# A change to a kernel

A Trainium2 kernel in raw Bass. Each change is traced through the code before it is run; then its result is given, and at the end why.

## The inputs

From the reference program:

~~~python
kernel_name = 'mk_lm_tower_d1_tok_ids1024_r4_e086c0'
~~~

The reference program's inputs, by name, type and shape:

~~~text
x: int32 [4, 2048]
L0_tok_emb_0: float32 [5000, 256]
L0_tok_proj_0: float32 [256, 256]
L0_tok_emb_1: float32 [5000, 64]
L0_tok_proj_1: float32 [256, 64]
L0_tok_emb_2: float32 [15000, 16]
L0_tok_proj_2: float32 [256, 16]
L0_tok_emb_3: float32 [7000, 4]
L0_tok_proj_3: float32 [256, 4]
L0_attn_Wq: float32 [256, 256]
L0_attn_Wk: float32 [256, 256]
L0_attn_Wv: float32 [256, 256]
L0_attn_Wo: float32 [256, 256]
L0_attn_fmq_w: float32 [32, 32]
L0_attn_fmq_b: float32 [32]
L0_attn_fmk_w: float32 [32, 32]
L0_attn_fmk_b: float32 [32]
L0_attn_rms_w: float32 [32]
L0_ffn_router_prob: float32 [4, 512, 4]
L0_ffn_norm_w: float32 [256]
L0_ffn_norm_b: float32 [256]
L0_ffn_q_w: float32 [256, 256]
L0_ffn_q_b: float32 [256]
L0_ffn_k_w: float32 [256, 256]
L0_ffn_k_b: float32 [256]
L0_ffn_v_w: float32 [256, 256]
L0_ffn_v_b: float32 [256]
L0_ffn_o_w: float32 [256, 256]
L0_ffn_o_b: float32 [256]
~~~

## The kernel

This version passes the check below. Parts that the changes do not touch are left out, as marked.

~~~python
import concourse.bass as bass
from concourse import mybir
from contextlib import ExitStack
import numpy as np
F32 = mybir.dt.float32
F32R = mybir.dt.float32r
I32 = mybir.dt.int32
ALU = mybir.AluOpType
ACT = mybir.ActivationFunctionType
AX = mybir.AxisListType
P = 128
B, T, D, H, E = 4, 2048, 256, 8, 4
DH = D // H
KD = D // P
NB = T // E
TB = NB // P
CUT = [0, 5000, 10000, 25000, 32000]
DE = [256, 64, 16, 4]
ECOL = [0, 256, 320, 336, 340]
TAIL = ECOL[4] - 256
EPS = 1e-5
QSCALE = float(2 * DH) ** -0.5
# ... lines 23 to 26 left out
class Chain:
    def __init__(self, eng, sem, base=0):
        self.eng, self.sem, self.base, self.k = eng, sem, base, 0
    def link(self, ins):
        self.k += 1
        ins.then_inc(self.sem, 1)
        self.eng.wait_ge(self.sem, self.base + self.k)
def rsqrt(dve, chain, out, v, half):
    chain.link(dve.tensor_scalar(out.bitcast(I32), v.bitcast(I32), -0.5, float(0x5F3759DF),
                                 ALU.mult, ALU.add))
    for step in range(3):
        chain.link(dve.tensor_tensor(half, v, out, ALU.mult))
        chain.link(dve.scalar_tensor_tensor(half, half, -0.5, out, ALU.mult, ALU.mult))
        chain.link(dve.scalar_tensor_tensor(out, half, 1.5, out, ALU.add, ALU.mult))
# ... lines 41 to 44 left out
def token_stage(nc, a, scr):
    ctx = ExitStack()
    with ctx:
        def sb(name, shape, dt=F32):
            return ctx.enter_context(nc.sbuf_tensor(name, shape, dt))
        sems = {}
        def sem(name):
            if name not in sems:
                sems[name] = ctx.enter_context(nc.semaphore("s1_" + name))
            return sems[name]
        bank = [ctx.enter_context(nc.psum_tensor(f"tb{i}", [P, 512], F32)) for i in range(8)]
        ident = sb("ident", [P, P])
        mask = sb("mask", [P, 4, P])
        bq_feat = sb("bq_feat", [P, 1])
        bk_feat = sb("bk_feat", [P, 1])
        fq_b = sb("fq_b", [P, KD])
        fk_b = sb("fk_b", [P, KD])
        fv_b = sb("fv_b", [P, D])
        nw = sb("nw", [P, KD])
        nb = sb("nb", [P, KD])
        index = sb("index", [P, 4, B * T // P], I32)
        member = sb("member", [P, 4, B * T // P])
        s_proj = [sb(f"s_proj{i}", [P, 3, D], F32R) for i in range(2)]
        s_wq = [sb(f"s_wq{i}", [P, KD, 2 * D], F32R) for i in range(2)]
        s_wk = [sb(f"s_wk{i}", [P, KD, 2 * D], F32R) for i in range(2)]
# ... lines 70 to 80 stand in the diff
            fm_q = tmp("fm_q", [P, 4, 2, DH])
            fm_k = tmp("fm_k", [P, 4, 2, DH])
            rms_col = tmp("rms_col", [P, 1])
            wv_t = tmp("wv_t", [P, KD, D])
            wo_t = tmp("wo_t", [P, KD, D])
            wo_s = tmp("wo_s", [P, KD, D])
# ... lines 87 to 127 stand in the diff
                    pool.memset(mask[:, :, :], 1.0).then_inc(sem("const"), 1)
                    pool.wait_ge(sem("const"), 2)
                    pool.affine_select(out=ident[:, :], in_=ident[:, :], compare_op=ALU.not_equal, fill=1.0,
                                       base=0, pattern=[[-1, P]], channel_multiplier=1).then_inc(sem("const"), 1)
# ... lines 132 to 175 stand in the diff
                                      fm_q[:, :, :, :].rearrange("p a b c -> p (a b c)"), start=True, stop=True)
                            last = pe.matmul(bank[2 * k + 1][:, j * 256:j * 256 + 256],
                                             wk_rows[:, j, k * P:k * P + P],
# ... lines 179 to 186 stand in the diff
        both = sb("both", [P, 3, TB])
        mean = sb("mean", [P, TB])
        veps = sb("veps", [P, TB])
        scale, shift = ({k: sb(f"{n}_{k}", [P, TB]) for k in ("x1", "x2", "xn")} for n in ("scale", "shift"))
        x1 = sb("x1", [P, TB, D])
        x1_t = [sb(f"x1_t{i}", [P, KD, NB], F32R) for i in range(2)]
        feat_q = sb("feat_q", [P, 2, PAIRS, NB])
        feat_k = sb("feat_k", [P, 2, PAIRS, NB])
        v_sb = sb("v_sb", [P, 2, TB, D])
# ... lines 196 to 198 left out
        o_sb = sb("o_sb", [P, TB, D])
        o_sq = sb("o_sq", [P, D])
        ss = sb("ss", [P, TB * H])
        rrms = sb("rrms", [P, TB * H])
        o_n = sb("o_n", [P, TB, D])
        o_nt = [sb(f"o_nt{i}", [P, KD, NB], F32R) for i in range(2)]
        h1 = sb("h1", [P, TB, D])
        x2 = sb("x2", [P, TB, D])
        resid = sb("resid", [P, TB, D])
        xn = sb("xn", [P, TB, D])
        xn_f = sb("xn_f", [P, KD, NB])
        xn_t = [sb(f"xn_t{i}", [P, KD, NB], F32R) for i in range(2)]
        newton = sb("newton", [P, TB * H])
        hi = sb("hi", [P, 4, NB], F32R)
        lo = sb("lo", [P, 4, NB], F32R)
        v2 = sb("v2", [P, TB, D])
        BLOCKS = B * E
# ... lines 216 to 222 left out
                for u in (2, 3):
                    run(BLOCKS - E + u, BLOCKS // E - 1, u)
            return all_turns
        def place(t, u):
            return t + u // E, u % E
        def is_last(n):
            return isinstance(n, int) and n == BLOCKS - 1
        FRONT_LINKS, LINKS, OLD_LINKS, LAST_LINKS = 14, 62, 29, 48
# ... lines 231 to 244 stand in the diff
                        .then_inc(sem("resid_ready"), 1)
                def turn(n, t, u):
# ... lines 247 to 256 stand in the diff
            @block.sync
            def _(sp):
                def turn(n, t, u):
                    b, e = place(t, u)
                    cols = slice(e * NB, e * NB + NB)
                    sp.wait_ge(sem("resid_ready"), n + 1)
                    sp.dma_start(scr["resid"][bass.ds(n, 1)].rearrange("a p t d -> (a p) t d"),
                                 resid[:, :, :]).then_inc(sem("resid_stored"), 16)
                    for j in range(4):
                        row = 4 * b + 2 * (j % 2) + j // 2
                        sp.wait_ge(sem("hi_ready"), 4 * n + j + 1)
                        sp.dma_start(scr["hi"][bass.ds(row, 1), :, cols].rearrange("a p c -> (a p) c"),
                                     hi[:, j, :].bitcast(F32)).then_inc(sem("hi_stored"), 16)
                        sp.wait_ge(sem("lo_ready"), 4 * n + j + 1)
                        sp.dma_start(scr["lo"][bass.ds(row, 1), :, cols].rearrange("a p c -> (a p) c"),
                                     lo[:, j, :].bitcast(F32)).then_inc(sem("lo_stored"), 16)
                    sp.wait_ge(sem("v2_ready"), n + 1)
                    for k in range(KD):
                        sp.dma_start(scr["v"][bass.ds(8 * b + 4 * k + e, 1)].rearrange("a p t d -> (a p) t d"),
                                     v2[:, :, k * P:k * P + P]).then_inc(sem("v2_stored"), 16)
                turns(turn)(sp)
                sp.wait_ge(sem("resid_stored"), 16 * 4 * B)
                sp.wait_ge(sem("hi_stored"), 64 * 4 * B)
                sp.wait_ge(sem("lo_stored"), 64 * 4 * B)
                sp.wait_ge(sem("v2_stored"), 32 * 4 * B)
            @block.tensor
            def _(pe):
                def front_a(f, par, first):
# ... lines 285 to 288 left out
                    for k in range(3):
                        w = P if k < 2 else TAIL
                        for tile in range(TB):
                            mm = pe.transpose(bank[k][0:w, tile * P:tile * P + P],
                                              emb[:, par, tile, k * P:k * P + w], ident[:, :])
                        mm.then_inc(sem("emb_t_done"), 1)
                def front_b(f):
                    pe.wait_ge(sem("emb_t_ready"), f + 1)
                    for tile in range(TB):
                        out = bank[tile // 2][:, (tile % 2) * D:(tile % 2) * D + D]
                        for k in range(3):
                            w = P if k < 2 else TAIL
                            mm = split_product(pe, out, [x[0:w, k, tile * P:tile * P + P] for x in emb_t],
                                               [x[0:w, k, :] for x in s_proj], k == 0, k == 2)
                        if tile % 2:
                            mm.then_inc(sem("h_done"), 1)
                def front_c(f):
# ... lines 306 to 309 left out
                    for k in range(KD):
                        for tile in range(TB):
# ... lines 312 to 314 left out
                def front_d(f, part):
                    if part == "queries":
                        pe.wait_ge(sem("x1_t_ready"), f + 1)
                    for j in {"queries": range(PAIRS), "keys": range(PAIRS, 2 * PAIRS), "values": ()}[part]:
                        if j >= 3:
                            pe.wait_ge(sem("exp_done"), 8 * f + j - 2)
                        w = s_wq if j < PAIRS else s_wk
                        cols = slice(j % PAIRS * P, j % PAIRS * P + P)
# ... lines 323 to 326 left out
                    for half in range(2) if part == "values" else ():
                        pe.wait_ge(sem("exp_done"), 8 * f + 6 + half)
                        for tile in (2 * half, 2 * half + 1):
                            out = bank[(8 + half) % 3][:, (tile % 2) * D:(tile % 2) * D + D]
                            for k in range(KD):
                                mm = split_product(pe, out, [x[:, k, tile * P:tile * P + P] for x in x1_t],
                                                   [x[:, k, :] for x in s_wv], k == 0, k == KD - 1)
                        mm.then_inc(sem("v_done"), 1)
                def chunk_scores(n, e, c):
                    par = e % 2
# ... lines 337 to 341 left out
                    cols = slice(c * P, c * P + P)
                    for pair in range(PAIRS):
                        mm = pe.transpose(bank[3][:, pair * P:pair * P + P], feat_k[:, par, pair, cols],
                                          ident[:, :])
                    mm.then_inc(sem("k_tok_done"), 1)
                    for h in range(H):
                        r = slice(64 * (h % 2), 64 * (h % 2) + 64)
                        mm = pe.matmul(bank[4 + h % 2][:, (h // 2) * P:(h // 2) * P + P],
                                       feat_k[r, par, h // 2, cols], feat_q[r, par, h // 2, cols],
# ... lines 351 to 353 left out
                def chunk_outputs(n, b, e, c):
                    par = e % 2
# ... lines 356 to 476 left out
            def _(act):
                def normalize(n, name, out, src):
                    act.wait_ge(sem(name + "_stats"), n + 1)
                    for tile in range(TB):
                        ins = act.activation(out[:, tile, :], src[:, tile, :], ACT.Identity,
                                             scale=scale[name][:, tile:tile + 1],
                                             bias=shift[name][:, tile:tile + 1])
                    ins.then_inc(sem(name + "_ready"), 1)
                def front_a(f):
                    for k in range(3):
                        w = P if k < 2 else TAIL
                        act.wait_ge(sem("emb_t_done"), 3 * f + k + 1)
                        act.copy(emb_t[0][0:w, k, :], bank[k][0:w, :]).then_inc(sem("emb_t_rounded"), 1)
                def front_b(f, par):
                    for half in range(2):
                        act.wait_ge(sem("h_done"), 2 * f + half + 1)
                        act.mul(h_sb[:, par, 2 * half:2 * half + 2, :].rearrange("p a b -> p (a b)"),
                                bank[half][:, :], float(D) ** 0.5).then_inc(sem("h_ready"), 1)
                def front_c(f):
                    for k in range(KD):
                        act.wait_ge(sem("x1_t_done"), 2 * f + k + 1)
                        act.copy(x1_t[0][:, k, :], bank[k][:, :]).then_inc(sem("x1_t_rounded"), 1)
                def front_d(f, par, part):
# ... lines 500 to 504 left out
                    for half in range(2) if part == "values" else ():
                        act.wait_ge(sem("v_done"), 2 * f + half + 1)
                        ins = act.copy(v_sb[:, par, 2 * half:2 * half + 2, :]
                                       .rearrange("p a b -> p (a b)"), bank[(8 + half) % 3][:, :])
                    if part == "values":
                        ins.then_inc(sem("v_ready"), 1)
                def keys(n, c):
                    act.wait_ge(sem("k_tok_done"), 4 * n + c + 1)
                    act.copy(k_tok[:, c % 2, :], bank[3][:, :]).then_inc(sem("k_tok_ready"), 1)
                def outputs(n, c):
                    act.wait_ge(sem("o_t_done"), 4 * n + c + 1)
                    act.copy(o_t[:, :], bank[6][:, 0:D]).then_inc(sem("o_t_ready"), 1)
                def by_token(n, c):
                    act.wait_ge(sem("o_done"), 4 * n + c + 1)
                    act.copy(o_sb[:, c, :], bank[6][:, D:2 * D]).then_inc(sem("o_ready"), 1)
                def back_f(n):
                    for k in range(KD):
                        act.wait_ge(sem("o_nt_done"), 2 * n + k + 1)
                        act.copy(o_nt[0][:, k, :], bank[4 + k][:, :]).then_inc(sem("o_nt_rounded"), 1)
                def back_h(n, b, e):
                    for k, m in enumerate(MK[e]):
                        act.wait_ge(sem("xn_t_done"), 5 * b + NKSUM[e] + k + 1)
                        act.activation(xn_f[0:m, k, :], bank[2 - 2 * k][0:m, :], ACT.Identity,
                                       scale=nw[0:m, k:k + 1], bias=nb[0:m, k:k + 1])\
                            .then_inc(sem("xn_f_ready"), 1)
                        act.wait_ge(sem("xn_f_ready"), 5 * b + NKSUM[e] + k + 1)
                        act.copy(xn_t[0][0:m, k, :], xn_f[0:m, k, :]).then_inc(sem("xn_t_rounded"), 1)
                def back_i(n):
                    if not (isinstance(n, int) and n == 0):
                        act.wait_ge(sem("hi_stored"), 64 * n)
                    for j in range(4):
                        act.wait_ge(sem("qk_done"), 4 * n + j + 1)
                        b = fq_b if j < 2 else fk_b
                        act.activation(hi[:, j, :], bank[(j + 1) % 3][:, :], ACT.Identity,
                                       bias=b[:, j % 2:j % 2 + 1]).then_inc(sem("hi_ready"), 1)
                def turn(n, t, u):
                    par = (u + 1) % 2
# ... lines 542 to 551 left out
                    if new:
                        front_b(n + 1, par)
# ... lines 554 to 562 left out
                    if new:
                        normalize(n + 1, "x1", x1, h_sb[:, par])
# ... lines 565 to 570 left out
                    if new:
                        front_d(n + 1, par, "queries")
                    by_token(n, 3)
                    if new:
                        front_d(n + 1, par, "keys")
                    back_f(n)
                    if new:
                        front_d(n + 1, par, "values")
# ... lines 579 to 587 left out
                back_h(BLOCKS - 1, B - 1, E - 1)
                back_i(BLOCKS - 1)
            @block.vector
            def _(dve):
                def layernorm(c, name, src):
                    for tile in range(TB):
                        ins = dve.bn_stats(stats[:, tile, :], src[:, tile, :])
                    c.link(ins)
                    dve.tensor_tensor(both[:, 0, :], stats[:, :, 1], stats[:, :, 4], ALU.add)
                    dve.tensor_tensor(both[:, 1, :], stats[:, :, 1], stats[:, :, 4], ALU.subtract)
                    c.link(dve.tensor_tensor(both[:, 2, :], stats[:, :, 2], stats[:, :, 5], ALU.add))
                    dve.tensor_scalar(mean[:, :], both[:, 0, :], -0.5, None, ALU.mult)
                    dve.tensor_scalar(both[:, 2, :], both[:, 2, :], 1.0 / D, EPS, ALU.mult, ALU.add)
                    c.link(dve.tensor_tensor(both[:, 1, :], both[:, 1, :], both[:, 1, :], ALU.mult))
                    c.link(dve.scalar_tensor_tensor(veps[:, :], both[:, 1, :], 0.25, both[:, 2, :],
                                                    ALU.mult, ALU.add))
# ... lines 604 to 612 stand in the diff
                        out = emb[:, par, :, ECOL[i]:ECOL[i + 1]]
                        m = member[:, i, bass.ds(4 * f, 4)].unsqueeze(2).broadcast_to([P, TB, DE[i]])
                        ins = dve.tensor_tensor(out, out, m, ALU.mult)
                    ins.then_inc(sem("masked"), 1)
                def front_a2(f):
                    for k in range(3):
                        w = P if k < 2 else TAIL
                        dve.wait_ge(sem("emb_t_rounded"), 3 * f + k + 1)
                        ins = dve.tensor_tensor(emb_t[1][0:w, k, :], bank[k][0:w, :],
                                                emb_t[0][0:w, k, :].bitcast(F32), ALU.subtract)
                    ins.then_inc(sem("emb_t_ready"), 1)
                def front_b(c, f, par):
                    dve.wait_ge(sem("h_ready"), 2 * f + 2)
                    layernorm(c, "x1", h_sb[:, par])
                def front_c(f):
                    for k in range(KD):
                        dve.wait_ge(sem("x1_t_rounded"), 2 * f + k + 1)
                        ins = dve.tensor_tensor(x1_t[1][:, k, :], bank[k][:, :],
                                                x1_t[0][:, k, :].bitcast(F32), ALU.subtract)
                    ins.then_inc(sem("x1_t_ready"), 1)
                def scores(n, e, c):
                    for g in range(2):
                        dve.wait_ge(sem("attn_done"), 8 * n + 2 * c + g + 1)
                        dve.tensor_tensor(attn_t[:, 4 * g:4 * g + 4, :],
                                          bank[4 + g][:, :].rearrange("p (h c) -> p h c", h=4),
                                          mask[:, :, :], ALU.mult).then_inc(sem("attn_ready"), 1)
                def new_state(n, e, c):
                    dve.wait_ge(sem("state_done"), 4 * n + c + 1)
                    ps = bank[7][:, 0:PAIRS * DH].rearrange("p (a b) -> p a b", a=PAIRS)
                    dve.tensor_tensor(state[0:64, :, 0:DH], state[0:64, :, 0:DH], ps[0:64, :, :], ALU.add)
                    dve.tensor_tensor(state[64:128, :, DH:64], state[64:128, :, DH:64],
                                      ps[64:128, :, :], ALU.add).then_inc(sem("state_ready"), 1)
                def squares(chain, n, c):
                    dve.wait_ge(sem("o_ready"), 4 * n + c + 1)
                    chain.link(dve.tensor_tensor(o_sq[:, :], o_sb[:, c, :], o_sb[:, c, :], ALU.mult))
                    chain.link(dve.tensor_reduce(ss[:, c * H:c * H + H],
                                                 o_sq[:, :].rearrange("p (h d) -> p h d", h=H), AX.X, ALU.add))
                def rms(chain, n):
                    chain.link(dve.tensor_scalar(ss[:, :], ss[:, :], QSCALE * QSCALE / DH, EPS,
                                                 ALU.mult, ALU.add))
                    rsqrt(dve, chain, rrms[:, :], ss[:, :], newton[:, :])
                    dve.tensor_tensor(o_n[:, :, :].rearrange("p t (h d) -> p (t h) d", h=H),
                                      o_sb[:, :, :].rearrange("p t (h d) -> p (t h) d", h=H),
                                      rrms[:, :].unsqueeze(2).broadcast_to([P, TB * H, DH]), ALU.mult)\
                        .then_inc(sem("o_n_ready"), 1)
                def back_f(n):
                    for k in range(KD):
                        dve.wait_ge(sem("o_nt_rounded"), 2 * n + k + 1)
                        ins = dve.tensor_tensor(o_nt[1][:, k, :], bank[4 + k][:, :],
                                                o_nt[0][:, k, :].bitcast(F32), ALU.subtract)
                    ins.then_inc(sem("o_nt_ready"), 1)
                def back_g(chain, n, par):
                    if not (isinstance(n, int) and n == 0):
                        dve.wait_ge(sem("resid_ready"), n)
                    for half in range(2):
                        dve.wait_ge(sem("attn_out_done"), 2 * n + half + 1)
                        ins = dve.tensor_tensor(h1[:, 2 * half:2 * half + 2, :]
                                                .rearrange("p a b -> p (a b)"), bank[6 + half][:, :],
                                                h_sb[:, par, 2 * half:2 * half + 2, :]
                                                .rearrange("p a b -> p (a b)"), ALU.add)
                    chain.link(ins)
# ... lines 674 to 680 left out
                def back_h(b, e):
                    for k, m in enumerate(MK[e]):
                        dve.wait_ge(sem("xn_t_rounded"), 5 * b + NKSUM[e] + k + 1)
                        dve.tensor_tensor(xn_t[1][0:m, k, :], xn_f[0:m, k, :],
                                          xn_t[0][0:m, k, :].bitcast(F32), ALU.subtract)\
                            .then_inc(sem("xn_t_ready"), 1)
                def back_i(n):
# ... lines 688 to 690 left out
                    for j in range(4):
                        dve.wait_ge(sem("hi_ready"), 4 * n + j + 1)
                        b = fq_b if j < 2 else fk_b
                        dve.scalar_tensor_tensor(lo[:, j, :], bank[(j + 1) % 3][:, :],
                                                 b[:, j % 2:j % 2 + 1], hi[:, j, :].bitcast(F32),
                                                 ALU.add, ALU.subtract).then_inc(sem("lo_ready"), 1)
                    for half in range(2):
                        dve.wait_ge(sem("v2_done"), 2 * n + half + 1)
                        ins = dve.tensor_tensor(v2[:, 2 * half:2 * half + 2, :],
                                                bank[2 - 2 * half][:, :].rearrange("p (a b) -> p a b", a=2),
                                                fv_b[:, :].unsqueeze(1).broadcast_to([P, 2, D]), ALU.add)
                    ins.then_inc(sem("v2_ready"), 1)
                def turn(n, t, u):
                    (b, e), (old_b, old_e) = place(t, u), place(t, u - 1)
                    old = not (isinstance(n, int) and n == 0)
                    new = not is_last(n)
                    chain = Chain(dve, sem("dve_order"), FRONT_LINKS + (LINKS * n - OLD_LINKS if old else 0))
                    if old:
                        back_g(chain, n - 1, old_e % 2)
                    if e == 0:
                        dve.wait_ge(sem("attn_done"), 8 * n + 1)
                        dve.memset(state[:, :, :], 0.0).then_inc(sem("state_ready"), 1)
# ... lines 713 to 719 stand in the diff
                        front_a2(n + 1)
                    new_state(n, e, 0)
                    squares(chain, n, 0)
                    scores(n, e, 1)
                    if old:
                        back_g3(chain, n - 1)
                    new_state(n, e, 1)
                    squares(chain, n, 1)
# ... lines 728 to 738 left out
                        front_c(n + 1)
                    new_state(n, e, 3)
                    if not (isinstance(n, int) and n + 2 >= BLOCKS):
                        front_a(n + 2, e % 2, 2 * t + u // 2 + 2)
                    squares(chain, n, 3)
                    rms(chain, n)
                    back_f(n)
                    assert not (old and new) or chain.k == LINKS, chain.k
# ... lines 747 to 754 stand in the diff
                front_b(chain, 0, 0)
                front_c(0)
                assert chain.k == FRONT_LINKS, chain.k
                turns(turn)(dve)
                n = BLOCKS - 1
                chain = Chain(dve, sem("dve_order"), FRONT_LINKS + LINKS * n - OLD_LINKS + LAST_LINKS)
                back_g(chain, n, n % 2)
                back_g2(chain, n)
                back_g3(chain, n)
                back_h(B - 1, E - 1)
                back_i(n)
def attention_stage(nc, a, scr):
    KT = T // P
    QB = T // 512
    SCALE = float(D) ** -0.5
# ... lines 770 to 773 left out
    HEADS = B * H
# ... lines 775 to 778 left out
    ROWS = 3 * DH
# ... lines 780 to 782 left out
    for kt in range(KT):
        for j in range(QB):
            seq.append(("scores", kt, j))
            seq_last.append(("scores", kt, j))
            for r in range(QB):
                if j == 0 and kt == next(k for k in range(KT) if max_end[k] >= KT * (r + 1)) + 1:
                    seq.append(("maxima", r))
    NU = len(seq)
    assert NU == KT * QB + QB
# ... lines 792 to 794 left out
    with ctx:
        def sb(name, shape, dt=F32):
            return ctx.enter_context(nc.sbuf_tensor(name, shape, dt))
        sems = {}
        def sem(name):
            if name not in sems:
                sems[name] = ctx.enter_context(nc.semaphore("s2_" + name))
            return sems[name]
        bank = [ctx.enter_context(nc.psum_tensor(f"ab{i}", [P, 512], F32)) for i in range(8)]
        max_bank, score_bank, out_bank, sum_bank = bank[0:3], bank[3:6], bank[6], bank[7]
        qs = [sb(f"qs{i}", [P, T], F32R) for i in range(U)]
        ks = [sb(f"ks{i}", [P, T], F32R) for i in range(U)]
        vs = [sb(f"vs{i}", [P, KT, DH]) for i in range(U)]
        probs = sb("probs", [P, RING, T])
        prob_sum = sb("prob_sum", [P, 2, T])
        ones = sb("ones", [P, DH])
        ident2 = sb("ident2", [P, P])
        one_rows = sb("one_rows", [2, T])
# ... lines 813 to 817 left out
        inv = sb("inv", [P, 512 // DH])
        inv_wide = sb("inv_wide", [P, 512 // DH, DH])
        inv_rows = sb("inv_rows", [P, 512])
        o_out = sb("o_out", [P, 512])
        with nc.Block() as block:
            @block.vector
            def _(dve):
                dve.memset(ones[:, :], 1.0)
                dve.memset(one_rows[:, :], 1.0).then_inc(sem("one_rows"), 1)
                dve.wait_ge(sem("one_rows"), 1)
                for u in range(U):
                    dve.tensor_copy(ks[u][ROWS:NEG, :], one_rows[:, :])
            @block.gpsimd
            def _(pool):
                pool.memset(ident2[:, :], 0.0).then_inc(sem("zero"), 1)
                pool.wait_ge(sem("zero"), 1)
                pool.affine_select(out=ident2[:, :], in_=ident2[:, :], compare_op=ALU.not_equal, fill=1.0,
                                   base=0, pattern=[[-1, P]], channel_multiplier=1)
# ... lines 836 to 845 left out
        with nc.Block() as block:
            @block.sync
            def _(sp):
                def load(t, u):
                    cols = slice(DH * u, DH * u + DH)
                    for dst, part, kind in ((qs[u][0:32, :], "hi", 0), (qs[u][32:64, :], "hi", 0),
                                            (qs[u][64:96, :], "lo", 0), (ks[u][0:32, :], "hi", 1),
                                            (ks[u][32:64, :], "lo", 1), (ks[u][64:96, :], "hi", 1)):
                        sp.dma_start(dst.bitcast(F32), scr[part][bass.ds(2 * t + kind, 1), cols, :]
                                     .rearrange("a p c -> (a p) c")).then_inc(sem(f"qk_loaded{u}"), 16)
                    for e in range(E):
                        sp.dma_start(vs[u][:, TB * e:TB * e + TB, :],
                                     scr["v"][bass.ds(4 * t + e, 1), :, :, cols]
                                     .rearrange("a p t d -> (a p) t d")).then_inc(sem(f"v_loaded{u}"), 16)
                def store(g, t, u):
                    sp.wait_ge(sem("out_ready"), g + 1)
                    for j in range(QB):
                        sp.dma_start(scr["attn"][bass.ds(4 * t + j, 1), DH * u:DH * u + DH, :]
                                     .rearrange("a d q -> (a d) q"), o_out[DH * j:DH * j + DH, :])\
                            .then_inc(sem("out_stored"), 16)
                def turn(g, t, u, last):
                    if isinstance(g, int) and g == 0:
                        return
                    if not (isinstance(t, int) and t == HEADS // U - 1):
                        sp.wait_ge(sem("pv_done"), KT * g)
                        load(t + 1, u - 1)
                    store(g - 1, t, u - 1)
                for u in range(U):
                    load(0, u)
                turns(turn)(sp)
                store(HEADS - 1, HEADS // U - 1, U - 1)
                sp.wait_ge(sem("out_stored"), 16 * QB * HEADS)
            @block.tensor
            def _(pe):
# ... lines 880 to 981 left out
            def _(act):
# ... lines 983 to 986 left out
                def copy_out(g):
                    act.wait_ge(sem("pv_done"), KT * (g + 1))
                    act.copy(o_raw[:, :], out_bank[:, :]).then_inc(sem("o_copied"), 1)
# ... lines 990 to 1022 left out
            def _(pool):
                def turn(g, t, u, last):
                    acc = prob_sum[:, u % 2, :]
                    for n in range(1, len(BY_POOL)):
                        kt = BY_POOL[n]
                        s = (seq_last if last else seq).index(("scores", kt, QB - 1))
                        pool.wait_ge(sem("unit_emptied"), QB + NU * g + s + 1)
                        other = probs[:, BY_POOL[0] % RING, :] if n == 1 else acc
                        pool.tensor_tensor(acc, other, probs[:, kt % RING, :], ALU.add)\
                            .then_inc(sem("pool_added"), 1)
                        pool.wait_ge(sem("pool_added"), NADD * g + n)
                turns(turn)(pool)
            @block.vector
            def _(dve):
                def reduce_unit(g, i):
# ... lines 1038 to 1042 left out
                    if i % KT == KT - 1:
                        c = Chain(dve, sem("dve_order"), 2 * (QB * g + r))
# ... lines 1045 to 1052 left out
                def invert(g):
# ... lines 1054 to 1056 left out
                    dve.reciprocal(inv[:, :], sums_t[:, 0:512:DH]).then_inc(sem("inv_ready"), 1)
# ... lines 1058 to 1081 left out
def output_stage(nc, a, scr, out):
    ctx = ExitStack()
    with ctx:
        def sb(name, shape, dt=F32):
            return ctx.enter_context(nc.sbuf_tensor(name, shape, dt))
        sems = {}
        def sem(name):
            if name not in sems:
                sems[name] = ctx.enter_context(nc.semaphore("s3_" + name))
            return sems[name]
        bank = [ctx.enter_context(nc.psum_tensor(f"ob{i}", [P, 2, D], F32)) for i in range(8)]
# ... lines 1093 to 1096 left out
        rows = out.rearrange("b (e t p) d -> (b e) p t d", e=E, p=P)
        with nc.Block() as block:
            @block.sync
            def _(sp):
                sp.dma_start(w_t[:, :, :], a["o_w_t"].rearrange("(k p) n -> p k n", p=P))\
                    .then_inc(sem("weights"), 16)
                sp.dma_start(bias[:, :], a["o_b"].rearrange("(a n) -> a n", a=1).broadcast_to([P, D]))\
                    .then_inc(sem("weights"), 16)
                def load(b, e):
                    for k, m in enumerate(MK[e]):
                        sp.dma_start(attn[e][0:m, k, :], scr["attn"][bass.ds(8 * b + 4 * k + e, 1), 0:m, :]
                                     .rearrange("a d q -> (a d) q")).then_inc(sem(f"attn_loaded{e}"), 16)
                    sp.dma_start(res[e][:, :, :], scr["resid"][bass.ds(4 * b + e, 1)]
                                 .rearrange("a p t d -> (a p) t d")).then_inc(sem(f"res_loaded{e}"), 16)
                for e in range(E):
                    load(0, e)
                with sp.Fori(0, B - 1) as b:
                    for e in range(E):
                        sp.wait_ge(sem(f"stored{e}"), 16 * (b + 1))
                        load(b + 1, e)
            @block.scalar
            def _(act):
                with act.Fori(0, B) as b:
                    for e in range(E):
                        act.wait_ge(sem("sum_ready"), 4 * b + e + 1)
                        act.dma_start(rows[bass.ds(4 * b + e, 1)].rearrange("a p t d -> (a p) t d"),
                                      res[e][:, :, :]).then_inc(sem(f"stored{e}"), 16)
                for e in range(E):
                    act.wait_ge(sem(f"stored{e}"), 16 * B)
            @block.tensor
            def _(pe):
                pe.wait_ge(sem("weights"), 32)
                def body(b, first):
                    for e in range(E):
                        m = D >> e
                        pe.wait_ge(sem(f"attn_loaded{e}"), 16 * NK[e] * (b + 1))
                        if not first:
                            pe.wait_ge(sem("sum_ready"), 4 * b + e - 3)
                        for tile in range(TB):
                            for k, mk in enumerate(MK[e]):
                                mm = pe.matmul(bank[2 * e + tile // 2][:, tile % 2, 0:m],
                                               attn[e][0:mk, k, tile * P:tile * P + P], w_t[0:mk, k, 0:m],
                                               start=(k == 0), stop=(k == NK[e] - 1))
                        mm.then_inc(sem("proj_done"), 1)
                body(0, True)
                with pe.Fori(1, B) as b:
                    body(b, False)
            @block.vector
            def _(dve):
                dve.wait_ge(sem("weights"), 32)
                with dve.Fori(0, B) as b:
                    for e in range(E):
                        m = D >> e
                        dve.wait_ge(sem(f"res_loaded{e}"), 16 * (b + 1))
                        dve.tensor_tensor(res[e][:, :, 0:m], res[e][:, :, 0:m],
                                          bias[:, 0:m].unsqueeze(1).broadcast_to([P, TB, m]), ALU.add)\
                            .then_inc(sem("biased"), 1)
                        dve.wait_ge(sem("biased"), 4 * b + e + 1)
                        dve.wait_ge(sem("proj_done"), 4 * b + e + 1)
                        for half in range(2):
                            x = res[e][:, 2 * half:2 * half + 2, 0:m]
                            ins = dve.tensor_tensor(x, bank[2 * e + half][:, :, 0:m], x, ALU.add)
                        ins.then_inc(sem("sum_ready"), 1)
# ... lines 1160 to 1203 left out
~~~

## The check

Each version is built for the chip and then run in the instruction-level simulator with its race detector on. The run must end, and the outputs must be finite and agree with the reference within bounds. A version can fail by a data race, a semaphore race, a deadlock, NaN or inf, wrong values, a read of memory that it has not written, or a refusal by the build. The simulator fills memory that was never written with NaN and refuses most reads of bytes that still belong to an earlier tile.

## Change 1, to the kernel above

~~~diff
--- before.py
+++ after.py
@@ -70,11 +70,24 @@
         s_wv, s_wo, s_fq, s_fk, s_fv = ([sb(f"{n}{i}", [P, KD, D], F32R) for i in range(2)]
                                         for n in ("s_wv", "s_wo", "s_fq", "s_fk", "s_fv"))
         state = sb("state", [P, PAIRS, 2 * DH])
+        idx_blk = sb("idx_blk", [P, 2, 4, TB], I32)
+        emb = sb("emb", [P, 2, TB, ECOL[4]])
+        tables = [a[f"emb_{i}"] for i in range(4)]
+        def index_block(dve, f, par):
+            dve.tensor_copy(idx_blk[:, par, :, :], index[:, :, bass.ds(4 * f, 4)]).then_inc(sem("indexed"), 1)
+        def gather(pool, par):
+            for tile in range(TB):
+                for i in range(4):
+                    pool.indirect_dma_start(
+                        emb[:, par, tile, ECOL[i]:ECOL[i + 1]], None, tables[i],
+                        bass.IndirectOffsetOnAxis(ap=idx_blk[:, par, i, tile:tile + 1], axis=0),
+                    ).then_inc(sem(f"gathered{par}"), 16)
         with ExitStack() as setup:
             def tmp(name, shape, dt=F32):
                 return setup.enter_context(nc.sbuf_tensor(name, shape, dt))
             tokens = tmp("tokens", [P, B * T // P], I32)
-            lower = tmp("lower", [P, B * T // P])
+            lower = tmp("lower", [P, 4, B * T // P])
+            above = tmp("above", [P, 4, B * T // P])
             proj_t = tmp("proj_t", [P, 3, D])
             wq_rows = tmp("wq_rows", [P, KD, D])
             wk_rows = tmp("wk_rows", [P, KD, D])
@@ -87,41 +100,31 @@
             fq_t = tmp("fq_t", [P, KD, D])
             fk_t = tmp("fk_t", [P, KD, D])
             fv_t = tmp("fv_t", [P, KD, D])
+            LOADS = 20
             with nc.Block() as block:
+                loaded_splits = [([x[:, :, :] for x in dst], src[:, :, :]) for dst, src in (
+                    (s_wv, wv_t), (s_fq, fq_t), (s_fk, fk_t), (s_fv, fv_t), (s_wo, wo_s))]
+                loaded_splits.append(([x[:, 0:2, :] for x in s_proj], proj_t[:, 0:2, :]))
+                loaded_splits.append(([x[0:TAIL, 2, :] for x in s_proj], proj_t[0:TAIL, 2, :]))
+                combined_splits = [([x[:, k, :] for x in dst], bank[2 * k + i][:, :])
+                                   for k in range(KD) for i, dst in enumerate((s_wq, s_wk))]
+                rows = lambda w: w.rearrange("(k p) n -> p k n", p=P)
+                column = lambda v: v.rearrange("(p a) -> p a", a=1)
                 @block.sync
                 def _(sp):
-                    def load(dst, src):
+                    sp.dma_start(tokens[:, :], a["tokens"]).then_inc(sem("tokens_loaded"), 16)
+                    loads = [(wq_rows[:, :, :], rows(a["Wq"])), (wk_rows[:, :, :], rows(a["Wk"])),
+                             (wv_t[:, :, :], rows(a["Wv_t"])), (fq_t[:, :, :], rows(a["q_w_t"])),
+                             (fk_t[:, :, :], rows(a["k_w_t"])), (fv_t[:, :, :], rows(a["v_w_t"])),
+                             (wo_t[:, :, :], rows(a["Wo_t"])),
+                             (proj_t[:, 0:2, :], rows(a["proj_0_t"])), (proj_t[0:64, 2, :], a["proj_1_t"]),
+                             (proj_t[64:80, 2, :], a["proj_2_t"]), (proj_t[80:84, 2, :], a["proj_3_t"]),
+                             (fv_b[:, :], a["v_b"].rearrange("(a n) -> a n", a=1).broadcast_to([P, D]))]
+                    for dst, src in [(fq_b, "q_b"), (fk_b, "k_b"), (nw, "norm_w"), (nb, "norm_b")]:
+                        loads += [(dst[:, k:k + 1], column(a[src][k * P:(k + 1) * P])) for k in range(KD)]
+                    assert len(loads) == LOADS
+                    for dst, src in loads:
                         sp.dma_start(dst, src).then_inc(sem("loaded"), 16)
-                    n = 0
-                    rows = lambda w: w.rearrange("(k p) n -> p k n", p=P)
-                    sp.wait_ge(sem("zeroed"), 3)
-                    for dst, src in [(tokens[:, :], a["tokens"]),
-                                     (proj_t[:, 0:2, :], rows(a["proj_0_t"])),
-                                     (proj_t[0:64, 2, :], a["proj_1_t"]),
-                                     (proj_t[64:80, 2, :], a["proj_2_t"]),
-                                     (proj_t[80:84, 2, :], a["proj_3_t"]),
-                                     (wq_rows[:, :, :], rows(a["Wq"])), (wk_rows[:, :, :], rows(a["Wk"])),
-                                     (wv_t[:, :, :], rows(a["Wv_t"])), (wo_t[:, :, :], rows(a["Wo_t"])),
-                                     (fq_t[:, :, :], rows(a["q_w_t"])), (fk_t[:, :, :], rows(a["k_w_t"])),
-                                     (fv_t[:, :, :], rows(a["v_w_t"])),
-                                     (fv_b[:, :], a["v_b"].rearrange("(a n) -> a n", a=1).broadcast_to([P, D]))]:
-                        load(dst, src)
-                        n += 1
-                    for dst, src in [(fq_b, "q_b"), (fk_b, "k_b"), (nw, "norm_w"), (nb, "norm_b")]:
-                        for k in range(KD):
-                            load(dst[:, k:k + 1], a[src][k * P:(k + 1) * P].rearrange("(p a) -> p a", a=1))
-                            n += 1
-                    for j in range(4):
-                        rows32 = slice(DH * j, DH * j + DH)
-                        load(rms_col[rows32, :], a["rms_w"].rearrange("(p a) -> p a", a=1))
-                        load(bq_feat[rows32, :], a["fmq_b"].rearrange("(p a) -> p a", a=1))
-                        load(bk_feat[rows32, :], a["fmk_b"].rearrange("(p a) -> p a", a=1))
-                        n += 3
-                    assert n == 33
-                    for j in range(4):
-                        rows32 = slice(DH * j, DH * j + DH)
-                        sp.dma_start(fm_q[rows32, j, 0, :], a["fmq_w_t"]).then_inc(sem("fm_loaded"), 16)
-                        sp.dma_start(fm_k[rows32, j, 0, :], a["fmk_w_t"]).then_inc(sem("fm_loaded"), 16)
                 @block.gpsimd
                 def _(pool):
                     pool.memset(ident[:, :], 0.0).then_inc(sem("const"), 1)
@@ -132,44 +135,68 @@
                     pool.affine_select(out=mask[:, :, :], in_=mask[:, :, :], compare_op=ALU.is_ge, fill=0.0,
                                        base=0, pattern=[[0, 4], [1, P]], channel_multiplier=-1)\
                         .then_inc(sem("const"), 1)
+                    pool.wait_ge(sem("indexed"), 1)
+                    gather(pool, 0)
+                @block.scalar
+                def _(act):
+                    act.wait_ge(sem("zeroed"), 2)
+                    for j in range(4):
+                        rows32 = slice(DH * j, DH * j + DH)
+                        act.dma_start(fm_q[rows32, j, 0, :], a["fmq_w_t"]).then_inc(sem("fm_loaded"), 16)
+                        act.dma_start(fm_k[rows32, j, 0, :], a["fmk_w_t"]).then_inc(sem("fm_loaded"), 16)
+                    for j in range(4):
+                        rows32 = slice(DH * j, DH * j + DH)
+                        for dst, src in ((rms_col, "rms_w"), (bq_feat, "fmq_b"), (bk_feat, "fmk_b")):
+                            act.dma_start(dst[rows32, :], column(a[src])).then_inc(sem("by_head_loaded"), 16)
+                    act.wait_ge(sem("loaded"), LOADS * 16)
+                    for n, (dst, src) in enumerate(loaded_splits):
+                        if src is wo_s:
+                            act.wait_ge(sem("wo_scaled"), 1)
+                        act.copy(dst[0], src).then_inc(sem("rounded"), 1)
+                    for k in range(KD):
+                        act.wait_ge(sem("feat_w"), k + 1)
+                        for dst, src in combined_splits[2 * k:2 * k + 2]:
+                            act.copy(dst[0], src).then_inc(sem("rounded"), 1)
                 @block.vector
                 def _(dve):
+                    c = Chain(dve, sem("setup_dve"))
                     dve.memset(fm_q[:, :, :, :], 0.0).then_inc(sem("zeroed"), 1)
                     dve.memset(fm_k[:, :, :, :], 0.0).then_inc(sem("zeroed"), 1)
                     dve.memset(state[:, :, :], 0.0).then_inc(sem("zeroed"), 1)
-                    dve.wait_ge(sem("loaded"), 33 * 16)
+                    dve.wait_ge(sem("tokens_loaded"), 16)
+                    for i in range(4):
+                        dve.tensor_scalar(lower[:, i, :], tokens[:, :], float(CUT[i]), 0.0,
+                                          ALU.subtract, ALU.max)
+                        dve.tensor_scalar(above[:, i, :], tokens[:, :], float(CUT[i]), None, ALU.is_ge)
+                        ins = dve.tensor_scalar(member[:, i, :], tokens[:, :], float(CUT[i + 1]), None,
+                                                ALU.is_lt)
+                    c.link(ins)
+                    for i in range(4):
+                        ins = dve.tensor_scalar(index[:, i, :], lower[:, i, :],
+                                                float(CUT[i + 1] - CUT[i] - 1), None, ALU.min)
+                    c.link(ins)
+                    index_block(dve, 0, 0)
+                    index_block(dve, 1, 1)
+                    c.link(dve.tensor_tensor(member[:, :, :], member[:, :, :], above[:, :, :], ALU.mult))
                     dve.wait_ge(sem("fm_loaded"), 8 * 16)
-                    c = Chain(dve, sem("setup_dve"))
                     for fm in (fm_q, fm_k):
-                        c.link(dve.tensor_scalar(fm[:, :, 1, :], fm[:, :, 0, :], -1.0, None, ALU.mult))
+                        dve.tensor_scalar(fm[:, :, 1, :], fm[:, :, 0, :], -1.0, None, ALU.mult)\
+                            .then_inc(sem("negated"), 1)
+                    dve.wait_ge(sem("by_head_loaded"), 12 * 16)
                     for b in (bq_feat, bk_feat):
                         for r in (DH, 3 * DH):
-                            c.link(dve.tensor_scalar(b[r:r + DH, :], b[r:r + DH, :], -1.0, None, ALU.mult))
-                    for k in range(KD):
-                        c.link(dve.tensor_scalar(wo_s[:, k, :], wo_t[:, k, :], rms_col[:, 0:1], QSCALE,
-                                                 ALU.mult, ALU.mult))
-                    for i in range(4):
-                        c.link(dve.tensor_scalar(lower[:, :], tokens[:, :], float(CUT[i]), 0.0,
-                                                 ALU.subtract, ALU.max))
-                        c.link(dve.tensor_scalar(index[:, i, :], lower[:, :], float(CUT[i + 1] - CUT[i] - 1), None,
-                                                 ALU.min))
-                        c.link(dve.tensor_scalar(lower[:, :], tokens[:, :], float(CUT[i]), None, ALU.is_ge))
-                        c.link(dve.tensor_scalar(member[:, i, :], tokens[:, :], float(CUT[i + 1]), None, ALU.is_lt))
-                        c.link(dve.tensor_tensor(member[:, i, :], member[:, i, :], lower[:, :], ALU.mult))
-                    def split(dst, src):
-                        c.link(dve.tensor_copy(dst[0], src))
-                        c.link(dve.tensor_tensor(dst[1], src, dst[0].bitcast(F32), ALU.subtract))
-                    for dst, src in ((s_wv, wv_t), (s_wo, wo_s), (s_fq, fq_t), (s_fk, fk_t), (s_fv, fv_t)):
-                        split([x[:, :, :] for x in dst], src[:, :, :])
-                    split([x[:, 0:2, :] for x in s_proj], proj_t[:, 0:2, :])
-                    split([x[0:TAIL, 2, :] for x in s_proj], proj_t[0:TAIL, 2, :])
-                    for k in range(KD):
-                        dve.wait_ge(sem("feat_w"), k + 1)
-                        split([x[:, k, :] for x in s_wq], bank[2 * k][:, :])
-                        split([x[:, k, :] for x in s_wk], bank[2 * k + 1][:, :])
+                            dve.tensor_scalar(b[r:r + DH, :], b[r:r + DH, :], -1.0, None, ALU.mult)
+                    dve.wait_ge(sem("loaded"), LOADS * 16)
+                    dve.tensor_scalar(wo_s[:, :, :], wo_t[:, :, :], rms_col[:, 0:1], QSCALE,
+                                      ALU.mult, ALU.mult).then_inc(sem("wo_scaled"), 1)
+                    dve.wait_ge(sem("wo_scaled"), 1)
+                    for n, (dst, src) in enumerate(loaded_splits + combined_splits):
+                        dve.wait_ge(sem("rounded"), n + 1)
+                        dve.tensor_tensor(dst[1], src, dst[0].bitcast(F32), ALU.subtract)
                 @block.tensor
                 def _(pe):
-                    pe.wait_ge(sem("setup_dve"), 2)
+                    pe.wait_ge(sem("negated"), 2)
+                    pe.wait_ge(sem("loaded"), LOADS * 16)
                     for k in range(KD):
                         for j in range(KD):
                             pe.matmul(bank[2 * k][:, j * 256:j * 256 + 256], wq_rows[:, j, k * P:k * P + P],
@@ -179,8 +206,6 @@
                                              fm_k[:, :, :, :].rearrange("p a b c -> p (a b c)"),
                                              start=True, stop=True)
                         last.then_inc(sem("feat_w"), 1)
-        idx_blk = sb("idx_blk", [P, 2, 4, TB], I32)
-        emb = sb("emb", [P, 2, TB, ECOL[4]])
         emb_t = [sb(f"emb_t{i}", [P, 3, NB], F32R) for i in range(2)]
         h_sb = sb("h_sb", [P, 2, TB, D])
         stats = sb("stats", [P, TB, 6])
@@ -231,14 +256,6 @@
         with nc.Block() as block:
             @block.gpsimd
             def _(pool):
-                tables = [a[f"emb_{i}"] for i in range(4)]
-                def gather(par):
-                    for tile in range(TB):
-                        for i in range(4):
-                            pool.indirect_dma_start(
-                                emb[:, par, tile, ECOL[i]:ECOL[i + 1]], None, tables[i],
-                                bass.IndirectOffsetOnAxis(ap=idx_blk[:, par, i, tile:tile + 1], axis=0),
-                            ).then_inc(sem(f"gathered{par}"), 16)
                 def residual(n):
                     pool.wait_ge(sem("x2_ready"), n + 1)
                     pool.tensor_tensor(resid[:, :, :], h1[:, :, :], x2[:, :, :], ALU.add)\
@@ -247,10 +264,8 @@
                     if not (isinstance(n, int) and n == 0):
                         residual(n - 1)
                     if not (isinstance(n, int) and n + 2 >= BLOCKS):
-                        gather(u % 2)
-                pool.wait_ge(sem("indexed"), 2)
-                gather(0)
-                gather(1)
+                        gather(pool, u % 2)
+                gather(pool, 1)
                 pool.wait_ge(sem("indexed"), 3)
                 turns(turn)(pool)
                 residual(BLOCKS - 1)
@@ -604,9 +619,6 @@
                     rsqrt(dve, c, scale[name][:, :], veps[:, :], newton[:, 0:TB])
                     dve.tensor_tensor(shift[name][:, :], mean[:, :], scale[name][:, :], ALU.mult)\
                         .then_inc(sem(name + "_stats"), 1)
-                def index_block(f, par):
-                    dve.tensor_copy(idx_blk[:, par, :, :], index[:, :, bass.ds(4 * f, 4)])\
-                        .then_inc(sem("indexed"), 1)
                 def front_a(f, par, count):
                     dve.wait_ge(sem(f"gathered{par}"), 256 * count)
                     for i in range(4):
@@ -713,7 +725,7 @@
                         dve.wait_ge(sem("state_ready"), 17 * b + 1)
                     scores(n, e, 0)
                     if not (isinstance(n, int) and n + 2 >= BLOCKS):
-                        index_block(n + 2, e % 2)
+                        index_block(dve, n + 2, e % 2)
                     if old:
                         back_g2(chain, n - 1)
                     if new:
@@ -747,8 +759,6 @@
                     assert old or chain.k == LINKS - OLD_LINKS, chain.k
                     assert new or chain.k == LAST_LINKS, chain.k
                 chain = Chain(dve, sem("dve_order"))
-                index_block(0, 0)
-                index_block(1, 1)
                 front_a(0, 0, 1)
                 front_a2(0)
                 front_a(1, 1, 1)
~~~

### Trace

1. The hunks in order.
 - Hunk 1: moves `idx_blk`, `emb`, `tables`, `index_block` and `gather` ahead of the setup stack; widens `lower` to four planes; adds `above`.
 - Hunk 2: `LOADS = 20`, lists `loaded_splits` and `combined_splits`; sync loads tokens on `tokens_loaded` and the rest on `loaded`.
 - Hunk 3: the pool gathers block 0 in setup. A new scalar program issues the `fm_loaded` and `by_head_loaded` DMAs and makes the rounded copies (`rounded`). The vector program is reordered (`negated`, `wo_scaled`). The PE waits on `negated` and `loaded`.
 - Hunk 4: removes the old allocation of `idx_blk` and `emb`.
 - Hunks 5 and 6: the main pool block keeps only `gather(pool, 1)` before `indexed` 3.
 - Hunks 7 to 9: `index_block` calls take `dve`; the two initial ones leave the main block.

2. Space. `emb` is 2*4*340*4 = 10880 bytes and `idx_blk` is 128 bytes, now live in setup. `lower` goes from 256 to 1024 bytes and `above` adds 1024. The main phase holds the same set as before. Growth is about 13 KiB in setup, where the large main-phase tensors do not yet exist, so it is small.

3. Load counts. The list has Wq, Wk, Wv_t, q_w_t, k_w_t, v_w_t, Wo_t (7), four projection pieces (11) and `fv_b` (12); the loop adds 4*2 = 8. That makes 20, so the assert holds and 320 is the full count. Tokens use a separate semaphore at 16. `fm_loaded` gets 8 DMAs, 128, and `by_head_loaded` gets 12, 192; both waits name the full sum, so no partial count of an in-flight DMA can satisfy them.

4. Can the fm DMAs land before the memsets? ACT waits `zeroed` 2. The first two increments are from `memset(fm_q...)` and `memset(fm_k...)`, and the Trainium skill gives VectorE a strict FIFO with increments fired on completion. The third, for `state`, is not needed by any setup reader. Closed by `act.wait_ge(sem("zeroed"), 2)`.

5. Token arithmetic on DVE. Twelve operations write `lower[:, i]`, `above[:, i]`, `member[:, i]`; `c.link(ins)` waits on the last of them. Then four operations write `index[:, i, :]` from `lower[:, i, :]`, linked on the last. For i = 0 the pair is subtract 0, max 0, then min 4999; for i = 3 it is subtract 25000, then min 6999. The planes do not overlap, so dropping the links between i values overwrites nothing. `member` times `above` follows the links and is itself linked.

6. Index blocks. `index_block(dve, 0, 0)` makes `indexed` 1 and writes only plane 0 of `idx_blk`; `index_block(dve, 1, 1)` makes it 2 on plane 1. The pool waits for 1 and gathers with plane 0, so plane 1 may be written meanwhile. Sixteen indirect DMAs of 16 bring `gathered0` to 256, which is what `front_a(0, 0, 1)` awaits. Those DMAs touch `idx_blk`, `emb` and DRAM tables, none of which is released with `setup`.

7. Main pool block. `gather(pool, 1)` has no wait of its own; does anything order it after `index_block(1, 1)`? The later linked `member` product is waited on by DVE before setup goes on, and the pool reaches this gather only in the following Block. The gather for block 2 still waits `indexed` 3, and DVE writes plane 0 for it only after `front_a(0, 0, 1)` saw `gathered0` at 256. The numbering 1, 2, 3 is the old one.

8. Negations and PE. `fm[:, :, 1, :]` is computed from plane 0 after `fm_loaded` 128, giving `negated` 2. PE waits for 2 and for `loaded` 320, so `wq_rows`, `wk_rows` and both fm tensors are ready. The bias negations follow `by_head_loaded` 192, and each touches a separate 32-partition piece. `rms_col` is covered by the same wait.

9. The split lists. `loaded_splits` holds wv, fq, fk, fv, wo, proj 0:2, proj tail: indices 0 to 6. `combined_splits` holds (s_wq, bank 0), (s_wk, bank 1), (s_wq, bank 2), (s_wk, bank 3): indices 7 to 10. ACT waits `feat_w` 1 before banks 0 and 1, and 2 before banks 2 and 3. DVE reads bank 0 after `rounded` 8, while ACT may be on bank 1; PE has then moved to banks 2 and 3. No bank is shared by two engines at once, and the DVE wait carries `feat_w` through ACT.

10. Who orders ACT's read of `wo_s`? The writer is DVE: `dve.tensor_scalar(wo_s[:, :, :], wo_t[:, :, :], rms_col[:, 0:1], ...)` with `.then_inc(sem("wo_scaled"), 1)`. The reader is ACT at n = 4: `act.copy(dst[0], src)`. The intended guard is `if src is wo_s: act.wait_ge(sem("wo_scaled"), 1)`. What object is `src` there? The list was built as `([x[:, :, :] for x in dst], src[:, :, :])`, so the stored second element is the slice `wo_s[:, :, :]`, an access pattern. `wo_s` itself is the tensor handle returned by `tmp`. Slicing a handle returns an AP, a different object, and `is` tests identity. The loop on ACT is:
 - n = 0: AP of `wv_t`, False.
 - n = 4: AP of `wo_s`, False as well.
 - n = 6: AP of `proj_t`, False.
 The wait on `wo_scaled` is therefore never emitted on ACT.

11. Does another edge cover it? Before n = 4, ACT has waited only on `zeroed` 2 (memsets at the start of DVE) and `loaded` 320 (sync DMAs). `feat_w` is waited on only after all seven copies. `wo_scaled` comes after DVE's waits on `fm_loaded`, `by_head_loaded` and `loaded`, and no increment from DVE after those reaches ACT. The edge in the other direction, `rounded`, is ACT to DVE, and DVE waits on it only after writing `wo_s`. So the write of `wo_s` and the ACT read are unordered.

12. Timing. ACT does four 512-element copies, which the Trainium skill prices at 186 + 0.833*512, about 613 ns each, before it touches `wo_s`. DVE must see 12 small DMAs complete, four bias operations, then the scaling. Either can come first. If ACT wins, it reads unwritten bytes; if DVE wins, the values are right, but the pair is still unordered.

13. The remaining DVE reads: `dve.wait_ge(sem("wo_scaled"), 1)` protects DVE's own read of `wo_s`, and `rounded` n + 1 protects each `dst[0]`. The last subtraction has no increment, and its readers are in the next Block.

14. Ranking. The missing ACT wait of step 10 holds on every schedule as an absent ordering, while an actual read of unwritten `wo_s` depends on timing. The other places closed. The forecast is that the race detector reports the DVE write of `wo_s` against the ACT copy that reads it.

Verdict before the run: it fails with a data race (chance of passing: 4 in 100).

### Result

The version failed with a data race.

~~~text
RaceCondition: Single-core race (core 0)
WRITE(wo_s) without proper synchronization with prior op READ(wo_s) which is Activation instruction #25, but this WRITE is only synchronized with Activation instructions through #0.
Prior Instruction I-159 : ACT TensorCopy out=[dt.float32r@s_wo0_set:[[512, 128], [1, 512]]] in=[dt.float32@wo_s_set:[[512, 128], [1, 512]]]  update:S[s1_rounded]++1
Current Instruction I-205 : DVE TensorScalarPtr wait:S[s1_loaded]>=320 out=[dt.float32@wo_s_set:[[512, 128], [1, 512]]] in=[dt.float32@wo_t_set:[[512, 128], [1, 512]], dt.float32@rms_col_set:[[1, 128], [1, 1]], 0.125] op0=AluOpType.mult reverse0=False op1=AluOpType.mult reverse1=False apply_transpose=False is_tensor_scalar_addr=False is_scalar_tensor_tensor=False is_tensor_tensor_scan=False negate_second_output=False  update:S[s1_wo_scaled]++1
~~~

## Trying a fix

Steps 10 and 11 found it: `src is wo_s` compares a slice with its handle, so Activation #25 (I-159) reads `wo_s` without a wait on `s1_wo_scaled`, and the write I-205 is synchronized only through #0. Index 4 must select the wait.

~~~diff
--- before.py
+++ after.py
@@ -151,5 +151,5 @@
                     act.wait_ge(sem("loaded"), LOADS * 16)
                     for n, (dst, src) in enumerate(loaded_splits):
-                        if src is wo_s:
+                        if n == 4:
                             act.wait_ge(sem("wo_scaled"), 1)
                         act.copy(dst[0], src).then_inc(sem("rounded"), 1)
~~~

Entry 4 of `loaded_splits` is `(s_wo, wo_s)`, so ACT now waits for the increment on DVE's scaling. No cycle forms: before it, DVE needs only sync's loads and the DMAs that ACT issued earlier, and waits on `rounded` later. No count or allocation changes. The remaining risk is a second fault behind the first, perhaps in the gather that spans the two Blocks, but the printed waits there look complete. Chance of passing: 90 in 100.

The patched version passed the check.

The pass confirms that ACT's wait on `wo_scaled` closes the race and builds no deadlock, for the simulator only, since the patched version was not run on a chip. The patch cures the fault and keeps all of the change. Because ACT runs its copies in order, the two projection copies at n = 5 and 6 now also stand behind that wait. The literal 4 is right only while `wo_s` keeps its place in `loaded_splits`.

## Why change 1 failed

The deciding rule comes from the Trainium skill's architecture overview: engines run in parallel and synchronize only through semaphores. Before the change DVE both scaled `wo_s` and rounded it, each operation through `c.link`, and no second engine read it. The change moved the rounding to ACT. On a chip (not run) the same missing edge would let ACT round unwritten or stale bytes into `s_wo[0]`.

The trace in hindsight. The forecast was right. Step 10 decided it, by asking what object `src` holds; step 11 ruled out every other edge, and step 14 named the reported pair. Recounts agree: 20 loads give 320, 8 and 12 DMAs give 128 and 192, sixteen gathers give 256, and `wo_s` stands at n = 4 of seven loaded splits. The result settles step 12's open order for the checker's run: the ACT read came first. It reports no NaN. Step 7 rests on the boundary between two Blocks, whose synchronization is not printed; the pass of the patched version fits it without proving it for a chip.

To carry over. When a wait is emitted under a Python condition while building the kernel, evaluate that condition on the objects actually stored in the list: a slice is not the handle it came from, so an `is` guard can silently drop the wait.
